# A change to a kernel

A Trainium2 kernel in raw Bass. Each change is traced through the code before it is run; then its result is given, and at the end why.

## The inputs

From the reference program:

~~~python
kernel_name = 'mk_decoder_preln_d1_seqx_r2_f0b5b6'
~~~

The reference program's inputs, by name, type and shape:

~~~text
x: float32 [2, 2048, 512]
ctx_1024: float32 [2, 77, 512]
L0_attn_W_q: float32 [512, 512]
L0_attn_W_k: float32 [512, 512]
L0_attn_W_v: float32 [512, 512]
L0_attn_W_o: float32 [512, 512]
L0_ffn_weights: float32 [512, 512]
L0_ffn_scale: float32 [512]
L0_ffn_bias: float32 [512]
~~~

## The kernel

This version passes the check below. Parts that the changes do not touch are left out, as marked.

~~~python
from contextlib import ExitStack
import numpy as np
import concourse.bass as bass
from concourse import mybir
F32 = mybir.dt.float32
F16 = mybir.dt.float16
ALU = mybir.AluOpType
ACT = mybir.ActivationFunctionType
AX_X = mybir.AxisListType.X
P = 128
B, S, D = 2, 2048, 512
H = 16
DK = D // H
T = 77
NTOK = B * S
CH = D // P
BLK = 512
TB = BLK // P
NBLK = NTOK // BLK
WS = 64.0
EPS = 1e-5
CLIP = 100.0
SM_SCALE = 1.0 / float(np.sqrt(np.float32(DK)))
KT = S // P
UQ = 1024
NU = B * H * S // UQ
# ... lines 27 to 35 stand in the diff
        return
    eng.wait_ge(sem, count)
def apart(eng, passed, *waits):
    for sem, c in waits:
        after(eng, sem, c)
    eng.sem_inc(passed)
def decoder_layer(nc, x, ctx_in, wq, wk, wv, wo, wf, fscale, fbias, ident_in, cos_in, sin_in, out):
    r_scr = nc.dram_tensor("r_scr", (2, UQ), F32, kind="Internal").ap()
    q_scr = nc.dram_tensor("q_scr", (B, 2, D, S), F16, kind="Internal").ap()
    k_scr = nc.dram_tensor("k_scr", (B, 2, D, S), F16, kind="Internal").ap()
    att_scr = nc.dram_tensor("att_scr", (B, D, S), F32, kind="Internal").ap()
    x_t = x.rearrange("b (n t p) d -> b n p t d", t=TB, p=P)
    x_s = x.rearrange("b (n t p) d -> b n p t d", t=TBLK // P, p=P)
    out_s = out.rearrange("b (n t p) d -> b n p t d", t=TBLK // P, p=P)
    with ExitStack() as top:
        def sb(name, shape, dt, st=top):
            return st.enter_context(nc.sbuf_tensor(name, shape, dt))
        def sem(name, st=top):
            return st.enter_context(nc.semaphore(name))
# ... lines 55 to 69 stand in the diff
        ctxr = sb("ctxr", [T, B, 2, D], F16)
# ... lines 71 to 128 stand in the diff
        self.fsc, self.fbi = fsc, fbi
        self.ctx_in, self.w_dram, self.fscale, self.fbias = ctx_in, (wo, wf), fscale, fbias
        self.sb, self.st = sb, st
        self.w_in = [sem(f"late_w_in{i}", st) for i in range(2)]
        self.c_in, self.sc_in = sem("c_in", st), sem("sc_in", st)
        self.signed = sem("signed", st)
        self.turned = sem("late_turned", st)
        self.hi_done, self.lo_done = sem("late_hi", st), sem("late_lo", st)
        self.c_hi = sem("c_hi", st)
        self.jobs = [("wo", c) for c in range(CH)] + [("ctx", b) for b in range(B)] + [("wf", c) for c in range(CH)]
        self.bank0, self.nbank = 0, 6
    def buffers(self, st):
        self.wraw = self.sb("late_wraw", [P, 2, CH, D], F32, st)
        self.craw = self.sb("craw", [T, B, D], F32, st)
    def bank(self, j):
        return self.bank0 + j % self.nbank
    def dst(self, j, half):
        m, c = self.jobs[j]
        if m == "wo":
            return self.wT["wo"][:, half, c, :]
        if m == "wf":
            return self.wfT[:, c, :]
        return self.ctxT[:, c, half, :, :]
    def src(self, j):
        bank = self.ps[:, self.bank(j), :]
        return bank.rearrange("p (c t) -> p c t", c=CH)[:, :, 0:T] if self.jobs[j][0] == "ctx" else bank
    def load(self, sp):
        for i, w in enumerate(self.w_dram):
            sp.dma_start(self.wraw[:, i, :, :], w.rearrange("(o p) i -> p o i", p=P)).then_inc(self.w_in[i], 16)
        sp.dma_start(self.craw[:, :, :], self.ctx_in.rearrange("b t d -> t b d")).then_inc(self.c_in, 16)
        for t, w in ((self.fsc, self.fscale), (self.fbi, self.fbias)):
            sp.dma_start(t[:, :], w.rearrange("(a d) -> a d", a=1).broadcast_to([P, D])).then_inc(self.sc_in, 16)
    def turn(self, pe):
        ps, ident = self.ps, self.ident
        for j, (m, c) in enumerate(self.jobs):
# ... lines 164 to 172 left out
            for o in range(CH):
                if m == "ctx":
                    ins = pe.transpose(ps[:, self.bank(j), o * P:o * P + T], self.craw[:, c, o * P:(o + 1) * P], ident[0:T, 0:T])
                else:
                    ins = pe.transpose(ps[:, self.bank(j), o * P:(o + 1) * P], self.wraw[:, 0 if m == "wo" else 1, o, c * P:(c + 1) * P],
                                       ident[:, :])
            ins.then_inc(self.turned, 1)
    def high(self, act):
        for j, (m, _) in enumerate(self.jobs):
            act.wait_ge(self.turned, j + 1)
            act.activation(self.dst(j, 0), self.src(j), ACT.Copy, scale=1.0 if m == "wf" else WS).then_inc(self.hi_done, 1)
    def early(self, act, dve):
        if act is not None:
            act.wait_ge(self.c_in, 16)
            for b in range(B):
                act.activation(self.ctxr[:, b, 0, :], self.craw[:, b, :], ACT.Copy, scale=WS).then_inc(self.c_hi, 1)
        if dve is not None:
            dve.wait_ge(self.w_in[1], 16)
            dve.tensor_scalar(self.wraw[:, 1, :, :], self.wraw[:, 1, :, :], 0.0, 0.5, ALU.is_ge, ALU.subtract).then_inc(self.signed, 1)
# ... lines 192 to 195 left out
            dve.tensor_scalar(self.fsc[:, :], self.fsc[:, :], 2.0, None, ALU.mult)
    def low(self, dve):
        for j, (m, _) in enumerate(self.jobs):
# ... lines 199 to 207 stand in the diff
        mv = sb("mv", [P, TB, 2], F32, st)
        var = sb("var", [P, TB], F32, st)
        std = sb("std", [P, TB], F32, st)
        rstd = sb("rstd", [P, TB], F32, st)
# ... lines 212 to 217 stand in the diff
        var_ok = sem("var_ok", st)
        std_ok = sem("std_ok", st)
        rstd_ok = sem("rstd_ok", st)
        normed = sem("normed", st)
        turned = sem("turned1", st)
# ... lines 223 to 231 left out
        stored = [sem(f"stored{i}", st) for i in range(2)]
        vps = sem("vps", st)
        v_ok = sem("v_ok", st)
        dve_passed = sem("dve_passed", st)
# ... lines 236 to 241 stand in the diff
            with eng.Fori(1, NBLK // 2) as i:
                for b in range(B):
                    body(i, b)
# ... lines 245 to 250 stand in the diff
                        g = NT * n + o
                        m, c0 = columns(o)
                        scr = (q_scr, k_scr)[m]
                        for half, ok in ((0, phi), (1, plo)):
                            sp.wait_ge(ok, g + 1)
                            sp.dma_start(scr[b, half, c0:c0 + P, bass.ds(i * BLK, BLK)],
                                         pair[:, o % 2, half, :]).then_inc(stored[o % 2], 16)
                def load(i, b):
                    n = 2 * i + b
                    sp.wait_ge(normed, TB * (n - 1))
                    sp.dma_start(xin[:, b, :, :], x_t[b, i]).then_inc(x_in[b], 16)
                with sp.Fori(0, NBLK // 2 - 1) as i:
# ... lines 263 to 275 stand in the diff
                def variance(i, b):
                    n = 2 * i + b
                    apart(dve, dve_passed, (stats, TB * (n + 1)))
                    for t in range(TB):
                        dve.bn_aggr(mv[:, t, :], stat[:, t, :]).then_inc(aggr, 1)
                    dve.wait_ge(aggr, TB * (n + 1))
# ... lines 282 to 286 left out
                def normalise(i, b, t):
# ... lines 288 to 290 left out
                    dve.tensor_scalar(xh[:, t, :], xin[:, b, t, :], mv[:, t, 0:1], rstd[:, t:t + 1],
                                      ALU.subtract, ALU.mult).then_inc(normed, 1)
# ... lines 293 to 298 left out
                def low(i, b):
                    n = 2 * i + b
# ... lines 301 to 307 stand in the diff
                            g, q = NT * n + o, NT // 2 * n + o // 2
                            dve.wait_ge(raw_ok, g + 1)
                            after(dve, phi, g - 3)
                            after(dve, plo, g - 3)
                            dve.tensor_tensor(prod[:, o // 2 % 2, EC, :], raw[:, o % 4, :], cos[:, bass.ds(i * BLK, BLK)],
                                              ALU.mult).then_inc(ec_ok, 1)
                        if 2 <= o < NT + 2:
# ... lines 315 to 320 left out
                            dve.tensor_tensor(prod[:, r // 2 % 2, into, :], prod[:, r // 2 % 2, into, :], prod[:, r // 2 % 2, other, :],
                                              ALU.add if e else ALU.subtract).then_inc(ro_ok, 1)
                        if o >= 3:
                            r = o - 3
                            dve.wait_ge(phi, NT * n + r + 1)
                            dve.tensor_tensor(pair[:, r % 2, 1, :], prod[:, r // 2 % 2, (EC, OC)[r % 2], :], pair[:, r % 2, 0, :],
                                              ALU.subtract).then_inc(plo, 1)
# ... lines 328 to 337 stand in the diff
                    rope(i - 1, 1, (i, 1))
                    low(i, 1)
                    rope(i, 0, None if last else (i + 1, 0))
# ... lines 341 to 347 stand in the diff
                    n = 2 * i + b
                    pe.wait_ge(normed, TB * (n + 1))
                    for c in range(CH):
                        g = CH * n + c
                        after(pe, xhi, g - 1)
                        after(pe, xlo, g - 1)
                        for t in range(TB):
                            ins = pe.transpose(ps[:, c % 2, t * P:(t + 1) * P], xh[:, t, c * P:(c + 1) * P], ident[:, :])
                        ins.then_inc(turned, 1)
                def three(dst, lhs, rhs):
                    k = 0
                    for c in range(CH):
                        for a, r in ((0, 0), (0, 1), (1, 0)):
# ... lines 361 to 390 stand in the diff
                    n = 2 * i + b
                    act.wait_ge(var_ok, n + 1)
                    act.activation(std[:, :], var[:, :], ACT.Sqrt).then_inc(std_ok, 1)
                def high(i, b):
                    n = 2 * i + b
                    after(act, vps, TB * (n - 1))
                    for c in range(CH):
                        act.wait_ge(turned, CH * n + c + 1)
                        act.activation(xT[:, b, 0, c, :], ps[:, c % 2, :], ACT.Copy).then_inc(xhi, 1)
                def split(g, o):
                    act.wait_ge(ro_ok, g + 1)
# ... lines 402 to 408 stand in the diff
                        act.wait_ge(proj, g + 1)
                        after(act, prod_ok, 3 * (NT // 2 * n + o // 2 - 1))
                        after(act, ec_ok, NT // 2 * n + o // 2 - 1)
                        act.activation(raw[:, o % 4, :], ps[:, 2 + o % 2, :], ACT.Copy, scale=1.0 / WS).then_inc(raw_ok, 1)
                        if o >= 2:
                            split(g - 2, o - 2)
                        if o == 6 and following:
                            root(*following)
# ... lines 417 to 429 stand in the diff
                    evacuate(i - 1, 1, (i, 1))
                    high(i, 1)
                    evacuate(i, 0, None if last else (i + 1, 0))
# ... lines 433 to 439 stand in the diff
                def body(i, b):
                    n = 2 * i + b
                    for o in range(0, NT, 2):
                        g, q = NT * n + o, NT // 2 * n + o // 2
                        even, odd = raw[:, o % 4, :], raw[:, o % 4 + 1, :]
                        apart(pool, pool_passed, (raw_ok, g + 1), (ro_ok, g - 2))
                        pool.tensor_tensor(prod[:, o // 2 % 2, ES, :], even, sin[:, bass.ds(i * BLK, BLK)], ALU.mult).then_inc(prod_ok, 1)
                        apart(pool, pool_passed, (raw_ok, g + 2), (phi, g - 2), (plo, g - 2))
# ... lines 448 to 491 stand in the diff
        d8_in = sem("d8_in", st)
        r8_ok = sem("r8_ok", st)
        r8_out = sem("r8_out", st)
        rb_in = sem("rb_in", st)
# ... lines 496 to 504 stand in the diff
            with eng.Fori(1, NHEAD // 2 - 1) as it:
                for s in range(ITER):
# ... lines 507 to 514 stand in the diff
        with nc.Block() as block:
            @block.gpsimd
            def _(pool):
                pool.memset(ones[:, :], 1.0).then_inc(init, 1)
                pool.wait_ge(init, 1)
                pool.memset(ks[MR:MR + 1, :, :], 1.0).then_inc(init, 1)
                pool.wait_ge(init, 2)
                def step(it, s):
                    k, u = s % KT, UNITS * it + s // KT
                    if k in POOL_TILES[1:]:
                        n = POOL_TILES.index(k)
                        pool.wait_ge(ex, ITER * it + s + 1)
# ... lines 527 to 530 left out
                        else:
                            after(pool, ps_p, NPA * u + n - 1)
                            first = acc
                        pool.tensor_tensor(acc, first, pr[:, s % NP, :], ALU.add).then_inc(ps_p, 1)
# ... lines 535 to 554 stand in the diff
                    sp.wait_ge(r8_ok, u + 1)
                    sp.dma_start(r_scr[p].rearrange("(p e) -> p e", p=P), r8[:, :]).then_inc(r8_out, 16)
                    sp.wait_ge(r8_out, 16 * (u + 1))
                    for j in range(4):
                        sp.dma_start(rb[j * DK:(j + 1) * DK, :],
                                     r_scr[p:p + 1, j * QB:(j + 1) * QB].broadcast_to([DK, QB])).then_inc(rb_in, 16)
                def store_att(b, i, w):
                    u = UNITS * (H // 2 * b + i) + w
                    par, uh = w // UH, w % UH
                    invert(u, w % 2)
                    sp.wait_ge(on_ok, u + 1)
                    for j in range(4):
# ... lines 567 to 592 stand in the diff
                        heads(b, i, False)
                    heads(b, H // 2 - 1, b == B - 1)
                sp.wait_ge(at_out, 64 * NU)
# ... lines 596 to 629 stand in the diff
                        ins = pe.matmul(ps[:, SC + 2 * (s % 2) + j, :], ks[:, par, k * P:(k + 1) * P], qs[:, par, q0:q0 + 512],
                                        start=True, stop=True)
                    ins.then_inc(sc, 1)
                def values(it, s):
                    g = ITER * it + s
                    par, k = head_of(s), s % KT
                    if s % HS == 0:
                        pe.wait_ge(v_copied, 2 * it + par + 1)
# ... lines 638 to 640 left out
                    for j in range(4):
                        ins = pe.matmul(ps[DK * j:DK * j + DK, OV, 0:QB], vh[:, par, k, :], pr[:, s % NP, j * QB:(j + 1) * QB],
                                        start=(k == 0), stop=(k == KT - 1), skip_group_check=True,
                                        tile_position=(0, DK * j))
                    if k not in POOL_TILES:
                        ins = row_sums(pr[:, s % NP, :])
                    ins.then_inc(pv, 1)
# ... lines 648 to 651 left out
                def row_sums(p):
                    for j in range(4):
                        ins = pe.matmul(ps[DK * j:DK * j + DK, OV, QB:2 * QB], ones[:, :], p[:, j * QB:(j + 1) * QB],
                                        start=False, stop=False, skip_group_check=True, tile_position=(0, DK * j))
                    return ins
# ... lines 657 to 675 stand in the diff
                def evacuate(u, p):
                    act.wait_ge(rs_all, u)
                    after(act, on_ok, u - 2)
                    act.activation(od[:, p, :], ps[:, OV, :], ACT.Copy).then_inc(od_ok, 1)
                def copy(it, par):
                    apart(act, passed, (pv, HS * (2 * it + par - 1)))
                    act.activation(vh[:, par, :, :], v_all[:, 2 * it + par, :, :], ACT.Copy).then_inc(v_copied, 1)
# ... lines 683 to 698 left out
                late.early(act, None)
                sweep(act, step)
                evacuate(NU, 1)
# ... lines 702 to 733 stand in the diff
                    after(dve, r8_out, 16 * (u - 1))
                    dve.reciprocal(r8[:, :], d8[:, :]).then_inc(r8_ok, 1)
                def normalise(it, w):
                    u = UNITS * it + w + 1
                    dve.wait_ge(rb_in, 64 * u)
# ... lines 739 to 755 stand in the diff
                late.low(dve)
                normalise(NHEAD // 2 - 1, 3)
def tail(nc, sb, sem, ps, wT, wfT, ctxT, ctxr, ident, fsc, fbi, x_s, att_scr, out_s):
    TT = TBLK // P
    NB = NTOK // TBLK
    G = 4
    HC = CH // 2
    with ExitStack() as st:
        xin = sb("xin3", [P, 2, TT, D], F32, st)
# ... lines 765 to 779 left out
        x_in = [sem(f"x_in3{p}", st) for p in range(2)]
# ... lines 781 to 783 left out
        turned = {g: sem(f"turned_{g}", st) for g in "BD"}
# ... lines 785 to 797 left out
        A_BANK, C_BANK, D_BANK, H_BANK = 6, 4, 4, 0
        T_BANK = {"D": 0, "B": 2}
        SPLITS = ((0, 0), (1, 0), (0, 1))
        class Slot:
            def __init__(self, k, r):
                self.k, self.r = k, r
# ... lines 804 to 817 left out
        with nc.Block() as block:
            @block.sync
            def _(sp):
                def load_attention(sl, off):
                    if blk := sl.block(off):
                        m, b, i, _ = blk
# ... lines 824 to 827 left out
                def load_x(sl, off):
                    if blk := sl.block(off):
                        m, b, i, _ = blk
# ... lines 831 to 837 left out
                def body(sl):
                    load_attention(sl, -2)
                    load_x(sl, -2)
                    store(sl)
# ... lines 842 to 887 left out
                        tiles("D", D_BANK, m, lambda t: [(xT2[:, a, c, t * P:(t + 1) * P], wfT[:, c, :])
                                                         for c in range(CH) for a in (0, 1)])
# ... lines 890 to 911 left out
                def high(g, sl, off, dst):
                    if not (blk := sl.block(off)):
                        return
                    for c in range(HC):
                        act.wait_ge(turned[g], HC * blk[0] + c + 1)
                        act.activation(dst[:, 0, 2 * c:2 * c + 2, :], ps[:, T_BANK[g] + c, :].rearrange("p (a t) -> p a t", a=2),
                                       ACT.Copy).then_inc(t_hi[g], 1)
# ... lines 919 to 940 left out
                def low(g, sl, off, dst):
                    if not (blk := sl.block(off)):
                        return
                    for c in range(HC):
                        dve.wait_ge(t_hi[g], HC * blk[0] + c + 1)
                        dve.tensor_tensor(dst[:, 1, 2 * c:2 * c + 2, :], ps[:, T_BANK[g] + c, :].rearrange("p (a t) -> p a t", a=2),
                                          dst[:, 0, 2 * c:2 * c + 2, :], ALU.subtract).then_inc(t_lo[g], 1)
# ... lines 948 to 986 left out
                            dve.wait_ge(tile["D"], TT * m + t + 1)
                            dve.tensor_tensor(y[:, b, t, :], ps[:, D_BANK + t, :], fsc[:, :], ALU.mult).then_inc(taken["D"], 1)
# ... lines 989 to 1000 left out
                def body(sl):
                    attention(sl, -1)
                    if blk := sl.block(3):
                        m, b, i, ring = blk
                        for t in range(TT):
                            n = TT * m + t
                            pool.wait_ge(taken["D"], n + 1)
                            pool.tensor_tensor(y[:, b, t, :], y[:, b, t, :], fbi[:, :], ALU.add).then_inc(biased, 1)
                            apart(pool, pool_passed, (biased, n + 1))
                            pool.tensor_scalar(y[:, b, t, :], y[:, b, t, :], CLIP, -CLIP, ALU.min, ALU.max).then_inc(clipped, 1)
                            pool.wait_ge(clipped, n + 1)
                            pool.tensor_tensor(y[:, b, t, :], y[:, b, t, :], xr[:, ring, t, :], ALU.add).then_inc(final, 1)
# ... lines 1013 to 1018 left out
    ident = np.eye(P, dtype=f)
# ... lines 1020 to 1038 left out
~~~

## The check

Each version is built for the chip and then run in the instruction-level simulator with its race detector on. The run must end, and the outputs must be finite and agree with the reference within bounds. A version can fail by a data race, a semaphore race, a deadlock, NaN or inf, wrong values, a read of memory that it has not written, or a refusal by the build. The simulator fills memory that was never written with NaN and refuses most reads of bytes that still belong to an earlier tile. The race detector takes semaphore waits and drains, with what follows from them, as order. Queue order serves between TensorE's matmuls and transposes, except in the row-tile case below; on another engine it does not order a compute instruction's write after an earlier compute instruction's read, whatever the distance. It also counts as data races, when nothing orders them, two engines on one PSUM bank and 32-partition quadrant, reads included; two matmuls from different row tiles of one tiling mode into one bank and quadrant; and two Pool instructions in which different Q7 cores both read or both write the same 16 partitions, the cores being counted from each operand's start partition. A wait on an engine's compute instruction covers its earlier compute instructions. Most reads of SBUF or PSUM bytes last written under another tensor's name are refused, padding included.

## Change 1, to the kernel above

~~~diff
--- before.py
+++ after.py
@@ -27,9 +27,15 @@
 NSTEP = NU * KT
 SR = 3 * DK
 MR = SR
-AHEAD = 22
+AHEAD = 24
 NP = 8
 POOL_TILES = (0, 1, 3, 4, 6, 7, 9, 10, 12, 13)
+UH = S // UQ
+QT = UQ // P
+KB = S // 512
+HS = UH * KT
+ITER = 2 * HS
+UNITS = ITER // KT
 TBLK = 256
 def after(eng, sem, count):
     if isinstance(count, int) and count <= 0:
@@ -55,15 +61,8 @@
         ps = top.enter_context(nc.psum_tensor("ps", [P, 8, 512], F32))
         ident = sb("ident", [P, P], F32)
         v_all = sb("v_all", [P, B * H, KT, DK], F32)
-        with ExitStack() as st:
-            wT = {m: sb(f"{m}T", [P, 2, CH, D], F16, st) for m in ("wq", "wk", "wv")}
-            cos = sb("cos", [P, S], F32, st)
-            sin = sb("sin", [P, S], F32, st)
-            xin = sb("xin", [P, 2, TB, D], F32, st)
-            tab_in = sem("tab_in", st)
-            x_in = [sem(f"x_in{i}", st) for i in range(2)]
-            weights(nc, sb, sem, ps, wT, ident, cos, sin, xin, tab_in, x_in, wq, wk, wv, x_t, ident_in, cos_in, sin_in)
-            project(nc, sb, sem, ps, wT, ident, v_all, cos, sin, xin, tab_in, x_in, x_t, q_scr, k_scr)
+        mxs = Maxima(sb, sem, ps, ident, q_scr, k_scr, top)
+        project(nc, sb, sem, ps, ident, v_all, mxs, x_t, (wq, wk, wv), ident_in, cos_in, sin_in, q_scr, k_scr)
         wT = {"wo": sb("woT", [P, 2, CH, D], F16)}
         wfT = sb("wfT", [P, CH, D], F16)
         ctxT = sb("ctxT", [P, B, 2, CH, T], F16)
@@ -71,58 +70,46 @@
         fsc = sb("fsc", [P, D], F32)
         fbi = sb("fbi", [P, D], F32)
         late = late_weights(sb, sem, ps, wT, wfT, ctxT, ctxr, ident, fsc, fbi, ctx_in, wo, wf, fscale, fbias, top)
-        attend(nc, sb, sem, ps, ident, v_all, q_scr, k_scr, r_scr, att_scr, late)
+        attend(nc, sb, sem, ps, v_all, mxs, r_scr, att_scr, late)
         tail(nc, sb, sem, ps, wT, wfT, ctxT, ctxr, ident, fsc, fbi, x_s, att_scr, out_s)
-def weights(nc, sb, sem, ps, wT, ident, cos, sin, xin, tab_in, x_in, wq, wk, wv, x_t, ident_in, cos_in, sin_in):
-    with ExitStack() as st:
-        wraw = sb("wraw", [P, 3, CH, D], F32, st)
-        w_in = [sem(f"w_in{i}", st) for i in range(3)]
-        id_in = sem("id_in", st)
-        turned = sem("turned", st)
-        hi_done = sem("hi_done", st)
-        lo_done = sem("lo_done", st)
-        NB = 8
-        mats = ("wq", "wk", "wv")
-        jobs = [(m, c) for m in range(3) for c in range(CH)]
-        def dst(j, half):
-            m, c = jobs[j]
-            return in_order(m, wT[mats[m]][:, half, c, :], "p (e r) -> p e r")
-        def src(j):
-            return in_order(jobs[j][0], ps[:, j % NB, :], "p (r e) -> p e r")
-        def in_order(m, a, pattern):
-            return a.rearrange(pattern, e=2) if m < 2 else a
-        with nc.Block() as block:
-            @block.sync
-            def _(sp):
-                sp.dma_start(ident[:, :], ident_in).then_inc(id_in, 16)
-                for i, w in enumerate((wq, wk, wv)):
-                    sp.dma_start(wraw[:, i, :, :], w.rearrange("(o p) i -> p o i", p=P)).then_inc(w_in[i], 16)
-                for b in range(B):
-                    sp.dma_start(xin[:, b, :, :], x_t[b, 0]).then_inc(x_in[b], 16)
-                sp.dma_start(cos[:, :], cos_in).then_inc(tab_in, 16)
-                sp.dma_start(sin[:, :], sin_in).then_inc(tab_in, 16)
-            @block.tensor
-            def _(pe):
-                pe.wait_ge(id_in, 16)
-                for j, (m, c) in enumerate(jobs):
-                    if c == 0:
-                        pe.wait_ge(w_in[m], 16)
-                    if j >= NB:
-                        pe.wait_ge(hi_done, j - NB + 1)
-                        pe.wait_ge(lo_done, j - NB + 1)
-                    for o in range(CH):
-                        ins = pe.transpose(ps[:, j % NB, o * P:(o + 1) * P], wraw[:, m, o, c * P:(c + 1) * P], ident[:, :])
-                    ins.then_inc(turned, 1)
-            @block.scalar
-            def _(act):
-                for j in range(len(jobs)):
-                    act.wait_ge(turned, j + 1)
-                    act.activation(dst(j, 0), src(j), ACT.Copy, scale=WS).then_inc(hi_done, 1)
-            @block.vector
-            def _(dve):
-                for j in range(len(jobs)):
-                    dve.wait_ge(hi_done, j + 1)
-                    dve.scalar_tensor_tensor(dst(j, 1), src(j), WS, dst(j, 0), ALU.mult, ALU.subtract).then_inc(lo_done, 1)
+class Weights:
+    BANKS = (2, 3, 4, 5, 6, 7)
+    def __init__(self, sb, sem, ps, ident, raw, dram, st):
+        self.T = [sb(f"w{m}T", [P, 2, CH, D], F16, st) for m in "qkv"]
+        self.ps, self.ident, self.raw, self.dram = ps, ident, raw, dram
+        self.w_in = [sem(f"w_in{i}", st) for i in range(3)]
+        self.turned = sem("w_turned", st)
+        self.hi_done = sem("w_hi", st)
+        self.lo_done = sem("w_lo", st)
+    def in_order(self, m, a, pattern):
+        return a.rearrange(pattern, e=2) if m < 2 else a
+    def dst(self, m, c, half):
+        return self.in_order(m, self.T[m][:, half, c, :], "p (e r) -> p e r")
+    def src(self, m, c):
+        return self.in_order(m, self.ps[:, self.bank(m, c), :], "p (r e) -> p e r")
+    def bank(self, m, c):
+        return self.BANKS[(CH * m + c) % len(self.BANKS)]
+    def load(self, sp, m):
+        sp.dma_start(self.raw[m], self.dram[m].rearrange("(o p) i -> p o i", p=P)).then_inc(self.w_in[m], 16)
+    def turn(self, pe, m):
+        pe.wait_ge(self.w_in[m], 16)
+        for c in range(CH):
+            j = CH * m + c
+            after(pe, self.hi_done, j - len(self.BANKS) + 1)
+            after(pe, self.lo_done, j - len(self.BANKS) + 1)
+            for o in range(CH):
+                ins = pe.transpose(self.ps[:, self.bank(m, c), o * P:(o + 1) * P], self.raw[m][:, o, c * P:(c + 1) * P],
+                                   self.ident[:, :])
+            ins.then_inc(self.turned, 1)
+    def high(self, act, m):
+        for c in range(CH):
+            act.wait_ge(self.turned, CH * m + c + 1)
+            act.activation(self.dst(m, c, 0), self.src(m, c), ACT.Copy, scale=WS).then_inc(self.hi_done, 1)
+    def low(self, dve, m):
+        for c in range(CH):
+            dve.wait_ge(self.hi_done, CH * m + c + 1)
+            dve.scalar_tensor_tensor(self.dst(m, c, 1), self.src(m, c), WS, self.dst(m, c, 0), ALU.mult, ALU.subtract)\
+                .then_inc(self.lo_done, 1)
 class late_weights:
     def __init__(self, sb, sem, ps, wT, wfT, ctxT, ctxr, ident, fsc, fbi, ctx_in, wo, wf, fscale, fbias, st):
         self.ps, self.wT, self.wfT, self.ctxT, self.ctxr, self.ident = ps, wT, wfT, ctxT, ctxr, ident
@@ -199,9 +186,12 @@
             if m != "wf":
                 dve.wait_ge(self.hi_done, j + 1)
                 dve.scalar_tensor_tensor(self.dst(j, 1), self.src(j), WS, self.dst(j, 0), ALU.mult, ALU.subtract).then_inc(self.lo_done, 1)
-def project(nc, sb, sem, ps, wT, ident, v_all, cos, sin, xin, tab_in, x_in, x_t, q_scr, k_scr):
+def project(nc, sb, sem, ps, ident, v_all, mxs, x_t, w_dram, ident_in, cos_in, sin_in, q_scr, k_scr):
     NT = 2 * CH
     with ExitStack() as st:
+        cos = sb("cos", [P, S], F32, st)
+        sin = sb("sin", [P, S], F32, st)
+        xin = sb("xin", [P, 2, TB, D], F32, st)
         xh = sb("xh", [P, TB, D], F32, st)
         xT = sb("xT", [P, 2, 2, CH, BLK], F16, st)
         stat = sb("stat", [P, TB, 6], F32, st)
@@ -212,6 +202,10 @@
         raw = sb("raw", [P, 4, BLK], F32, st)
         prod = sb("prod", [P, 2, 4, BLK], F32, st)
         EC, OS, OC, ES = range(4)
+        wt = Weights(sb, sem, ps, ident, (prod[:, 0, :, :], prod[:, 1, :, :], raw[:, :, :]), w_dram, st)
+        id_in = sem("id_in", st)
+        tab_in = sem("tab_in", st)
+        x_in = [sem(f"x_in{i}", st) for i in range(2)]
         pair = sb("pair", [P, 2, 2, BLK], F16, st)
         stats = sem("stats", st)
         aggr = sem("aggr", st)
@@ -236,6 +230,10 @@
         pool_passed = sem("pool_passed", st)
         def columns(o):
             return o // CH, (o % 2) * (D // 2) + (o % CH) // 2 * P
+        def v_bank(t, last):
+            return t % 2 if last else 6 + t % 2
+        def steps_beside(o):
+            return range(2 * (o - 1), 2 * o) if 1 <= o <= AHEAD // 2 else ()
         def loop(eng, body):
             for b in range(B):
                 body(0, b)
@@ -245,6 +243,14 @@
         with nc.Block() as block:
             @block.sync
             def _(sp):
+                sp.dma_start(ident[:, :], ident_in).then_inc(id_in, 16)
+                wt.load(sp, 0)
+                sp.dma_start(xin[:, 0, :, :], x_t[0, 0]).then_inc(x_in[0], 16)
+                wt.load(sp, 1)
+                sp.dma_start(xin[:, 1, :, :], x_t[1, 0]).then_inc(x_in[1], 16)
+                wt.load(sp, 2)
+                sp.dma_start(cos[:, :], cos_in).then_inc(tab_in, 16)
+                sp.dma_start(sin[:, :], sin_in).then_inc(tab_in, 16)
                 def body(i, b):
                     n = 2 * i + b
                     for o in range(NT):
@@ -263,13 +269,18 @@
                     for b in range(B):
                         load(i + 1, b)
                         body(i, b)
-                for b in range(B):
-                    body(NBLK // 2 - 1, b)
+                body(NBLK // 2 - 1, 0)
+                for o in range(2):
+                    sp.wait_ge(stored[o], 16 * NT * (NBLK - 1))
+                mxs.load(sp, 0, 0, 0)
+                mxs.load(sp, 0, 0, 1)
+                body(NBLK // 2 - 1, 1)
+                mxs.store_max(sp, (0, 0))
+                sp.wait_ge(mxs.m_in[0], 16)
                 for o in range(2):
                     sp.wait_ge(stored[o], 16 * NT * NBLK)
             @block.vector
             def _(dve):
-                dve.wait_ge(tab_in, 32)
                 def statistics(i, b, t):
                     dve.wait_ge(x_in[b], 16 * (i + 1))
                     dve.bn_stats(stat[:, t, :], xin[:, b, t, :]).then_inc(stats, 1)
@@ -301,7 +312,7 @@
                     for c in range(CH):
                         dve.wait_ge(xhi, CH * n + c + 1)
                         dve.tensor_tensor(xT[:, b, 1, c, :], ps[:, c % 2, :], xT[:, b, 0, c, :], ALU.subtract).then_inc(xlo, 1)
-                def rope(i, b, following):
+                def rope(i, b, following, beside=None):
                     n = 2 * i + b
                     for o in range(NT + 3):
                         if o % 2 == 0 and o < NT:
@@ -328,10 +339,20 @@
                         if following:
                             for do in norm_steps[o]:
                                 do(*following)
+                        if beside:
+                            beside(o)
+                def first_maxima(o):
+                    for s in steps_beside(o):
+                        mxs.reduce(dve, 0, s)
+                        mxs.negate(dve, 0, s)
+                wt.low(dve, 0)
                 norm(0, 0)
                 low(0, 0)
+                wt.low(dve, 1)
                 norm(0, 1)
                 low(0, 1)
+                wt.low(dve, 2)
+                dve.wait_ge(tab_in, 32)
                 rope(0, 0, (1, 0))
                 def two(i, last):
                     low(i, 0)
@@ -341,7 +362,9 @@
                 with dve.Fori(1, NBLK // 2 - 1) as i:
                     two(i, False)
                 two(NBLK // 2 - 1, True)
-                rope(NBLK // 2 - 1, 1, None)
+                rope(NBLK // 2 - 1, 1, None, first_maxima)
+                for o in range(NT + 3, NT + TB + 1):
+                    first_maxima(o)
             @block.tensor
             def _(pe):
                 def turn(i, b):
@@ -361,30 +384,48 @@
                             ins = pe.matmul(dst, lhs(a, c), rhs(r, c), start=(k == 0), stop=(k == 3 * CH - 1))
                             k += 1
                     return ins
-                def multiply(i, b):
+                def multiply(i, b, beside=None):
                     n = 2 * i + b
                     pe.wait_ge(xlo, CH * (n + 1))
                     for o in range(NT):
                         g = NT * n + o
                         m, c0 = columns(o)
-                        w = wT[("wq", "wk")[m]]
+                        w = wt.T[m]
                         after(pe, raw_ok, g - 1)
                         three(ps[:, 2 + o % 2, :], lambda a, c: w[:, a, c, c0:c0 + P],
                               lambda r, c: xT[:, b, r, c, :]).then_inc(proj, 1)
+                        if beside:
+                            beside(o)
                     for t in range(TB):
                         g = TB * n + t
                         after(pe, v_ok, g - 1)
-                        three(ps[:, 6 + t % 2, :], lambda a, c: xT[:, b, a, c, t * P:(t + 1) * P],
-                              lambda r, c: wT["wv"][:, r, c, :]).then_inc(vps, 1)
+                        three(ps[:, v_bank(t, beside), :], lambda a, c: xT[:, b, a, c, t * P:(t + 1) * P],
+                              lambda r, c: wt.T[2][:, r, c, :]).then_inc(vps, 1)
+                        if beside:
+                            beside(NT + t)
+                def first_maxima(o):
+                    for s in steps_beside(o):
+                        if s == 0:
+                            pe.wait_ge(v_ok, TB * (NBLK - 1))
+                        for j in range(2):
+                            mxs.scores(pe, 0, s, j)
+                        mxs.turn_max(pe, 0, s)
+                pe.wait_ge(id_in, 16)
+                wt.turn(pe, 0)
                 turn(0, 0)
+                wt.turn(pe, 1)
                 turn(0, 1)
+                wt.turn(pe, 2)
+                pe.wait_ge(wt.hi_done, 3 * CH)
+                pe.wait_ge(wt.lo_done, 3 * CH)
                 multiply(0, 0)
                 with pe.Fori(1, NBLK // 2) as i:
                     turn(i, 0)
                     multiply(i - 1, 1)
                     turn(i, 1)
                     multiply(i, 0)
-                multiply(NBLK // 2 - 1, 1)
+                multiply(NBLK // 2 - 1, 1, first_maxima)
+                first_maxima(NT + TB)
             @block.scalar
             def _(act):
                 def root(i, b):
@@ -402,7 +443,7 @@
                     if not (isinstance(g, int) and g < 2):
                         act.wait_ge(stored[o % 2], 16 * (g - o % 2))
                     act.activation(pair[:, o % 2, 0, :], prod[:, o // 2 % 2, (EC, OC)[o % 2], :], ACT.Copy).then_inc(phi, 1)
-                def evacuate(i, b, following):
+                def evacuate(i, b, following, last=False):
                     n = 2 * i + b
                     for o in range(NT):
                         g = NT * n + o
@@ -417,13 +458,16 @@
                     for t in range(TB):
                         act.wait_ge(vps, TB * n + t + 1)
                         act.activation(v_all[:, b * H:(b + 1) * H, i * TB + t, :],
-                                       ps[:, 6 + t % 2, :].rearrange("p (h d) -> p h d", h=H), ACT.Copy, scale=1.0 / WS).then_inc(v_ok, 1)
+                                       ps[:, v_bank(t, last), :].rearrange("p (h d) -> p h d", h=H), ACT.Copy, scale=1.0 / WS).then_inc(v_ok, 1)
                         if t < 2:
                             split(NT * (n + 1) - 2 + t, NT - 2 + t)
+                wt.high(act, 0)
                 root(0, 0)
                 high(0, 0)
+                wt.high(act, 1)
                 root(0, 1)
                 high(0, 1)
+                wt.high(act, 2)
                 evacuate(0, 0, (1, 0))
                 def two(i, last):
                     high(i, 0)
@@ -433,7 +477,7 @@
                 with act.Fori(1, NBLK // 2 - 1) as i:
                     two(i, False)
                 two(NBLK // 2 - 1, True)
-                evacuate(NBLK // 2 - 1, 1, None)
+                evacuate(NBLK // 2 - 1, 1, None, True)
             @block.gpsimd
             def _(pool):
                 pool.wait_ge(tab_in, 32)
@@ -448,44 +492,117 @@
                         pool.tensor_tensor(prod[:, o // 2 % 2, OS, :], odd, sin[:, bass.ds(i * BLK, BLK)], ALU.mult).then_inc(prod_ok, 1)
                         pool.tensor_tensor(prod[:, o // 2 % 2, OC, :], odd, cos[:, bass.ds(i * BLK, BLK)], ALU.mult).then_inc(prod_ok, 1)
                 loop(pool, body)
-def attend(nc, sb, sem, ps, ident, v_all, q_scr, k_scr, r_scr, att_scr, late):
-    UH = S // UQ
-    QT = UQ // P
-    KB = S // 512
-    HS = UH * KT
+def head_of(s):
+    return (s // HS) % 2
+def exists(it, s):
+    return not (isinstance(it, int) and ITER * it + s >= NSTEP)
+class Maxima:
+    BANKS = (4, 5, 7)
+    TURN_AT = 4
+    def __init__(self, sb, sem, ps, ident, q_scr, k_scr, st):
+        self.ps, self.ident, self.q_scr, self.k_scr = ps, ident, q_scr, k_scr
+        self.qs = sb("qs", [MR + 1, 2, S], F16, st)
+        self.ks = sb("ks", [MR + 1, 2, S], F16, st)
+        self.rmax = sb("rmax", [P, QT, KB], F32, st)
+        self.m8 = sb("m8", [P, QT], F32, st)
+        self.mrow = sb("mrow", [QT, P], F16, st)
+        self.qk_in = [sem(f"qk_in{i}", st) for i in range(2)]
+        self.mx = sem("mx", st)
+        self.md = sem("md", st)
+        self.m_all = sem("m_all", st)
+        self.m_t = sem("m_t", st)
+        self.m_r = sem("m_r", st)
+        self.m_in = [sem(f"m_in{i}", st) for i in range(2)]
+    def bank(self, i):
+        return self.BANKS[(i + (i >= self.TURN_AT)) % 3]
+    def load(self, sp, b, i, par):
+        EH = DK // 2
+        for scr, stack, halves in ((self.q_scr, self.qs, (0, 1, 0)), (self.k_scr, self.ks, (0, 0, 1))):
+            for r, half in enumerate(halves):
+                for e in range(2):
+                    r0 = r * DK + e * EH
+                    sp.dma_start(stack[r0:r0 + EH, par, :], scr[b, half, bass.ds(e * (D // 2) + (2 * i + par) * EH, EH), :])\
+                        .then_inc(self.qk_in[par], 16)
+    def store_max(self, sp, v):
+        it, w = v
+        u = 4 * it + w
+        par, uh = w // UH, w % UH
+        sp.wait_ge(self.m_r, u + 1)
+        sp.dma_start(self.qs[MR:MR + 1, par, uh * UQ:(uh + 1) * UQ], self.mrow[:, :]).then_inc(self.m_in[par], 16)
+    def scores(self, pe, it, s, j):
+        if not exists(it, s):
+            return
+        par, uh, k = head_of(s), (s // KT) % UH, s % KT
+        if s % HS == 0 and j == 0:
+            pe.wait_ge(self.qk_in[par], 192 * (it + 1 + (0 if s < ITER else 1)))
+        idx = 2 * k + j
+        qt, kb = idx // KB, idx % KB
+        u = UNITS * it + s // KT
+        if idx == self.TURN_AT + 2:
+            after(pe, self.m_r, u)
+        if idx in (self.TURN_AT, self.TURN_AT + 1):
+            after(pe, self.md, 2 * KT * u + idx - 1)
+        else:
+            after(pe, self.md, 2 * KT * u + idx - 2)
+        q0 = uh * UQ + qt * P
+        pe.matmul(self.ps[:, self.bank(idx), :], self.qs[0:SR, par, q0:q0 + P], self.ks[0:SR, par, kb * 512:(kb + 1) * 512],
+                  start=True, stop=True).then_inc(self.mx, 1)
+    def turn_max(self, pe, it, s):
+        if s % KT != self.TURN_AT // 2 - 1:
+            return
+        v = 4 * it + s // KT
+        if isinstance(v, int) and (v == 0 or v > NU):
+            return
+        pe.wait_ge(self.m_all, v)
+        after(pe, self.md, 2 * KT * v + (self.TURN_AT - 2 if exists(it, s) else 0))
+        pe.transpose(self.ps[0:QT, self.BANKS[self.TURN_AT % 3], 0:P], self.m8[:, :], self.ident[:, :]).then_inc(self.m_t, 1)
+    def reduce(self, dve, it, s):
+        if not exists(it, s):
+            return
+        a = ITER * it + s
+        u = 4 * it + s // KT
+        if s % KT == 0:
+            after(dve, self.m_all, u)
+        for j in range(2):
+            idx = 2 * (s % KT) + j
+            dve.wait_ge(self.mx, 2 * a + j + 1)
+            dve.tensor_reduce(self.rmax[:, idx // KB, idx % KB:idx % KB + 1], self.ps[:, self.bank(idx), :], AX_X, ALU.max).then_inc(self.md, 1)
+        if s % KT == KT - 1:
+            dve.wait_ge(self.md, 2 * a + 2)
+            after(dve, self.m_t, u)
+            dve.tensor_reduce(self.m8[:, :], self.rmax[:, :, :], AX_X, ALU.max).then_inc(self.m_all, 1)
+    def negate(self, dve, it, s):
+        if s % KT != self.TURN_AT // 2 - 1:
+            return
+        v = 4 * it + s // KT
+        if isinstance(v, int) and (v == 0 or v > NU):
+            return
+        dve.wait_ge(self.m_t, v)
+        q = s // KT - 2
+        if q >= 0:
+            dve.wait_ge(self.m_in[q // UH], 16 * (UH * it + q % UH + 1))
+        dve.tensor_scalar(self.mrow[:, :], self.ps[0:QT, self.BANKS[self.TURN_AT % 3], 0:P], -1.0, None, ALU.mult).then_inc(self.m_r, 1)
+def attend(nc, sb, sem, ps, v_all, mxs, r_scr, att_scr, late):
     QB = UQ // 4
     NPA = len(POOL_TILES) - 1
-    ITER = 2 * HS
     NHEAD = B * H
-    UNITS = ITER // KT
+    qs, ks = mxs.qs, mxs.ks
     with ExitStack() as st:
         late.buffers(st)
-        qs = sb("qs", [MR + 1, 2, S], F16, st)
-        ks = sb("ks", [MR + 1, 2, S], F16, st)
         vh = sb("vh", [P, 2, KT, DK], F32, st)
         ones = sb("ones", [P, DK], F32, st)
         psum_p = sb("psum_p", [P, 2, UQ], F32, st)
         pr = sb("pr", [P, NP, UQ], F32, st)
-        rmax = sb("rmax", [P, QT, KB], F32, st)
-        m8 = sb("m8", [P, QT], F32, st)
-        mrow = sb("mrow", [QT, P], F16, st)
         od = sb("od", [P, 2, 2 * QB], F32, st)
         d8 = sb("d8", [P, UQ // P], F32, st)
         r8 = sb("r8", [P, UQ // P], F32, st)
         rb = sb("rb", [P, QB], F32, st)
         on = sb("on", [P, QB], F32, st)
-        qk_in = [sem(f"qk_in{i}", st) for i in range(2)]
         init = sem("init", st)
         v_copied = sem("v_copied", st)
         sc = sem("sc", st)
         ex = sem("ex", st)
         pv = sem("pv", st)
-        mx = sem("mx", st)
-        md = sem("md", st)
-        m_all = sem("m_all", st)
-        m_t = sem("m_t", st)
-        m_r = sem("m_r", st)
-        m_in = [sem(f"m_in{i}", st) for i in range(2)]
         ps_p = sem("ps_p", st)
         rs_all = sem("rs_all", st)
         od_ok = sem("od_ok", st)
@@ -496,9 +613,7 @@
         on_ok = sem("on_ok", st)
         at_out = sem("at_out", st)
         passed = sem("passed", st)
-        SC, MX, OV, MISC = 0, 4, 6, 7
-        def head_of(s):
-            return (s // HS) % 2
+        SC, OV = 0, 6
         def sweep(eng, step):
             for s in range(ITER):
                 step(0, s)
@@ -507,8 +622,6 @@
                     step(it, s)
             for s in range(ITER):
                 step(NHEAD // 2 - 1, s)
-        def exists(it, s):
-            return not (isinstance(it, int) and ITER * it + s >= NSTEP)
         def adds(tiles, it, s):
             upto = sum(1 for k in tiles if k <= s % KT)
             return (len(tiles) - 1) * (UNITS * it + s // KT) + (max(1, upto - 1) if upto else 0)
@@ -535,20 +648,6 @@
                 sweep(pool, step)
             @block.sync
             def _(sp):
-                def load(b, i, par):
-                    EH = DK // 2
-                    for scr, stack, halves in ((q_scr, qs, (0, 1, 0)), (k_scr, ks, (0, 0, 1))):
-                        for r, half in enumerate(halves):
-                            for e in range(2):
-                                r0 = r * DK + e * EH
-                                sp.dma_start(stack[r0:r0 + EH, par, :], scr[b, half, bass.ds(e * (D // 2) + (2 * i + par) * EH, EH), :])\
-                                    .then_inc(qk_in[par], 16)
-                def store_max(v):
-                    it, w = v
-                    u = 4 * it + w
-                    par, uh = w // UH, w % UH
-                    sp.wait_ge(m_r, u + 1)
-                    sp.dma_start(qs[MR:MR + 1, par, uh * UQ:(uh + 1) * UQ], mrow[:, :]).then_inc(m_in[par], 16)
                 def invert(u, p):
                     sp.wait_ge(od_ok, u + 1)
                     sp.dma_start(d8[:, :], od[0:P:DK, p, QB:2 * QB]).then_inc(d8_in, 16)
@@ -567,26 +666,23 @@
                         q0 = uh * UQ + j * QB
                         sp.dma_start(att_scr[b, bass.ds((2 * i + par) * DK, DK), q0:q0 + QB],
                                      on[j * DK:(j + 1) * DK, :]).then_inc(at_out, 16)
-                load(0, 0, 0)
-                load(0, 0, 1)
-                store_max((0, 0))
                 late.load(sp)
                 def heads(b, i, last):
                     base = H // 2 * b + i
                     nb, ni = (b + 1, 0) if isinstance(i, int) and i + 1 == H // 2 else (b, i + 1)
-                    store_max((base, 1))
+                    mxs.store_max(sp, (base, 1))
                     store_att(b, i, 0)
-                    store_max((base, 2))
+                    mxs.store_max(sp, (base, 2))
                     if not last:
                         sp.wait_ge(sc, ITER * base + HS)
-                        load(nb, ni, 0)
+                        mxs.load(sp, nb, ni, 0)
                     store_att(b, i, 1)
-                    store_max((base, 3))
+                    mxs.store_max(sp, (base, 3))
                     store_att(b, i, 2)
                     if not last:
-                        store_max((base + 1, 0))
+                        mxs.store_max(sp, (base + 1, 0))
                         sp.wait_ge(sc, ITER * base + 2 * HS)
-                        load(nb, ni, 1)
+                        mxs.load(sp, nb, ni, 1)
                     store_att(b, i, 3)
                 for b in range(B):
                     with sp.Fori(0, H // 2 - 1) as i:
@@ -596,34 +692,11 @@
             @block.tensor
             def _(pe):
                 pe.wait_ge(init, 2)
-                def maxima(it, s):
-                    if not exists(it, s):
-                        return
-                    a = ITER * it + s
-                    par, uh, k = head_of(s), (s // KT) % UH, s % KT
-                    if s % HS == 0:
-                        pe.wait_ge(qk_in[par], 192 * (it + 1 + (0 if s < ITER else 1)))
-                    for j in range(2):
-                        idx = 2 * k + j
-                        qt, kb = idx // KB, idx % KB
-                        after(pe, md, 2 * a + j - 1)
-                        q0 = uh * UQ + qt * P
-                        pe.matmul(ps[:, MX + j, :], qs[0:SR, par, q0:q0 + P], ks[0:SR, par, kb * 512:(kb + 1) * 512],
-                                  start=True, stop=True).then_inc(mx, 1)
-                def turn_max(it, s):
-                    if s % KT != 1:
-                        return
-                    v = 4 * it + s // KT
-                    if isinstance(v, int) and (v == 0 or v > NU):
-                        return
-                    pe.wait_ge(m_all, v)
-                    after(pe, m_r, v - 1)
-                    pe.transpose(ps[0:QT, MISC, 0:P], m8[:, :], ident[:, :]).then_inc(m_t, 1)
                 def scores(it, s):
                     g = ITER * it + s
                     par, uh, k = head_of(s), (s // KT) % UH, s % KT
                     if k == 0:
-                        pe.wait_ge(m_in[par], 16 * (UH * it + uh + 1))
+                        pe.wait_ge(mxs.m_in[par], 16 * (UH * it + uh + 1))
                     after(pe, ex, g - 1)
                     for j in range(2):
                         q0 = uh * UQ + j * 512
@@ -657,19 +730,17 @@
                 def step(it, s):
                     scores(it, s)
                     sa = s + AHEAD
-                    maxima(it, sa)
-                    turn_max(it, sa)
+                    mxs.scores(pe, it, sa, 0)
                     if s >= 1:
                         values(it, s - 1)
                     elif not (isinstance(it, int) and it == 0):
                         values(it - 1, ITER - 1)
-                for s in range(AHEAD):
-                    maxima(0, s)
-                    turn_max(0, s)
+                    mxs.scores(pe, it, sa, 1)
+                    mxs.turn_max(pe, it, sa)
                 sweep(pe, step)
                 values(NHEAD // 2 - 1, ITER - 1)
                 pe.wait_ge(ex, NSTEP)
-                pe.wait_ge(md, 2 * NSTEP)
+                pe.wait_ge(mxs.md, 2 * NSTEP)
                 late.turn(pe)
             @block.scalar
             def _(act):
@@ -702,32 +773,6 @@
                 late.high(act)
             @block.vector
             def _(dve):
-                def maxima(it, s):
-                    if not exists(it, s):
-                        return
-                    a = ITER * it + s
-                    u = 4 * it + s // KT
-                    if s % KT == 0:
-                        after(dve, m_all, u)
-                    for j in range(2):
-                        idx = 2 * (s % KT) + j
-                        dve.wait_ge(mx, 2 * a + j + 1)
-                        dve.tensor_reduce(rmax[:, idx // KB, idx % KB:idx % KB + 1], ps[:, MX + j, :], AX_X, ALU.max).then_inc(md, 1)
-                    if s % KT == KT - 1:
-                        dve.wait_ge(md, 2 * a + 2)
-                        after(dve, m_t, u)
-                        dve.tensor_reduce(m8[:, :], rmax[:, :, :], AX_X, ALU.max).then_inc(m_all, 1)
-                def negate(it, s):
-                    if s % KT != 2:
-                        return
-                    v = 4 * it + s // KT
-                    if isinstance(v, int) and (v == 0 or v > NU):
-                        return
-                    dve.wait_ge(m_t, v)
-                    q = s // KT - 2
-                    if q >= 0:
-                        dve.wait_ge(m_in[q // UH], 16 * (UH * it + q % UH + 1))
-                    dve.tensor_scalar(mrow[:, :], ps[0:QT, MISC, 0:P], -1.0, None, ALU.mult).then_inc(m_r, 1)
                 def invert(it, w):
                     u = UNITS * it + w + 1
                     dve.wait_ge(d8_in, 16 * u)
@@ -739,17 +784,14 @@
                     after(dve, at_out, 64 * (u - 1))
                     dve.tensor_tensor(on[:, :], od[:, w % 2, 0:QB], rb[:, :], ALU.mult).then_inc(on_ok, 1)
                 def step(it, s):
-                    maxima(it, s + AHEAD)
-                    negate(it, s + AHEAD)
+                    mxs.reduce(dve, it, s + AHEAD)
+                    mxs.negate(dve, it, s + AHEAD)
                     for at, do in ((5, invert), (9, normalise)):
                         if s % KT == at:
                             if s >= KT:
                                 do(it, s // KT - 1)
                             elif not (isinstance(it, int) and it == 0):
                                 do(it - 1, UNITS - 1)
-                for s in range(AHEAD):
-                    maxima(0, s)
-                    negate(0, s)
                 late.early(None, dve)
                 sweep(dve, step)
                 invert(NHEAD // 2 - 1, 3)
~~~

### Trace

1. Hunks in order.
 - AHEAD goes from 22 to 24, and UH, QT, KB, HS, ITER, UNITS become module constants (2, 8, 4, 32, 64, 4).
 - The `weights` block is replaced by class `Weights` in `project`. It uses PSUM banks 2-7 and stages in `prod` and `raw`.
 - `Maxima` owns qs, ks, rmax, m8, mrow and their semaphores at `top`.
 - `project` gains the input DMAs, interleaved weight turns, an early head load, the first 24 maxima steps, and V banks 0/1 in the last block.
 - Maxima banks become 4, 5, 7 (were 4, 5), with the max transpose in bank 5 (was 7). `negate` moves from `s % KT == 2` to 1.
 - `attend` loses its prologue, and its PE step puts `values` between the two score matmuls.

2. Space. `project` holds wT 24576, cos+sin 16384, xin 16384, xh 8192, xT 16384, raw 8192, prod 16384 and pair 4096 bytes, which is 110592. `top` holds v_all 65536, ident 512, qs+ks 16384 and about 416 more, which is 82848. Together that is about 193.6 KB against the roughly 208 KiB (212992) that the Trainium skill's SBUF page calls usable. `attend` keeps its sum. `tail` now carries 16.8 KB more over a base near 106 KB; most of its buffers are left out, so that total cannot be formed.

3. Weight staging. Each of `prod[:, 0, :, :]`, `prod[:, 1, :, :]` and `raw[:, :, :]` is [128,4,512], the old wraw slice. Can ACT overwrite `raw` while PE still transposes from it? `wt.high(act, 2)` waits `turned` up to 12 before `evacuate(0,0)`. Pool and DVE write `prod` only after `raw_ok`, which follows that wait. The DMA writes precede PE's `wait_ge(self.w_in[m], 16)`. Names stay `prod` and `raw`, so no foreign bytes are read.

4. Weight banks. j=0..3 use banks 2-5, j=4..7 use 6,7,2,3, and j=8..11 use 4,5,6,7. j=6 waits hi/lo 1 (j=0, bank 2) and j=11 waits 6 (j=5, bank 7). ACT and DVE readers of one bank are separated by DVE's `hi_done` wait. `multiply(0,0)` writes banks 2, 3, 6, 7 after both reach 12, which also covers wt.T for PE.

5. Startup cycle? PE: turn W0, turn(0,0), W1, turn(0,1), W2. ACT: high W0, root, high, and so on in the same order. DVE: low W0, norm, low, and so on. W1's j=6 needs lo_done 1, already issued by DVE before norm(0,0). W2's j=11 needs lo_done 6, from `wt.low(dve, 1)`, which precedes norm(0,1). DVE reads cos only after its `tab_in` wait. Nothing circular appears.

6. Early head load. SP has issued bodies n=0..6, then waits each stored at 16·8·7=896. Per body and parity there are 4 tiles × 2 halves × 16 = 128, so 896 is the full total with nothing newer in flight. n=6 is b=0, i=3, so all of batch 0 is in scratch; heads 0 and 1 are batch 0. Body n=7 writes batch 1 only. The load makes 12 DMAs, 192 per parity, and PE waits 192. Parity 1 may stay in flight past the block, but its PE reader waits at sa=32.

7. Last block banks. `steps_beside` covers o=1..12, hence steps 0..23. PE calls o=0..7, 8..11, then 12. DVE calls 0..10, then 11 and 12. Both match AHEAD=24. Step 0 waits v_ok 28, so ACT has left bank 7. The V tiles in banks 0/1 come after `xlo` 32, which follows xhi. t=2 waits v_ok 29, i.e. tile t=0 read. Banks are disjoint from 4, 5, 7.

8. Does the interleave deadlock? PE at o=1 waits for qk_in, hence stored n=6, hence plo n=6. DVE's rope n=6 lies before rope n=7, and ACT's splits for n=6 need vps n=6, already issued. Middle trip, DVE o=5: phi r=2 comes from ACT at o=4 after proj o=4, which PE issued before beside(4). Late trip, DVE o=9: phi r=6 comes after vps t=0, issued before beside(8). DVE o=10: phi r=7 needs vps t=1, issued before beside(9), and ro r=7 from DVE o=9. At s=17 PE waits m_all 1 (DVE step 15, o=8) and md 34 (step 16). DVE then waits m_t 1 after reducing step 17. No loop closes. SP issues body n=7 before `store_max`, so pair buffers drain.

9. Maxima bank rotation by idx: 0:4, 1:5, 2:7, 3:4, turn:5, 4:7, 5:4, 6:5, 7:7, ..., 30:5, 31:7. That is 33 uses, a multiple of three. Ordinary idx waits md base+idx-2, covering idx-3. idx 4 needs idx 2 read (base+3) and idx 5 needs idx 3 read (base+4); both use idx-1. idx 6 waits m_r ≥ u, the negate of the transpose. The transpose waits md 32v+2, covering idx 1. Across units idx 1 waits 32u-1, covering idx 30. All same-bank PE and DVE accesses are ordered.

10. Does the final transpose meet `late.turn`, whose banks 0-5 include 5? PE's ending waits ex and md only, not m_r. However, unit 63's scores at s=48 wait m_in[1]=16·32, and that DMA follows SP's `wait_ge(self.m_r, 64)`. The negate read is therefore ordered before late's bank 5.

11. Steady state with the new offset. Negates fall at sa=33, 49, 65, 81, i.e. s=9, 25, 41, 57, with q=0..3. s=25 waits unit 1's store; SP reaches it after the previous unit 3's store_att, normalised at s=9. s=41 waits unit 2's store, behind unit 0's normalise at s=25. s=57 waits unit 3's store, behind unit 1's at s=41 and sc≥32. Each predecessor is earlier in DVE order. mrow is rewritten only after its DMA, and m8 only after `after(dve, self.m_t, u)`.

12. Reloading qs/ks parity 0 waits sc 64·it+32. By then PE is past sa=55, and parity 0 maxima ended at sa=31. It is needed at sa=64 (s=40). Parity 1 reloads at sc 64·(it+1) and is needed at the next s=8, before unit 3's normalise at s=9, which SP awaits only after the load. These hold.

13. First touches in `attend`: scores wait m_in[0] 16, filled in `project`. The Pool memset of ks row 96 does not overlap the rows 0-95 being loaded. `values` between score matmuls writes bank 6 only, so neither row tiles nor accumulation groups mix. DVE operands stay one PSUM input with legal SBUF outputs.

14. Weighing. No fault was found. The riskiest new access is the max transpose sharing bank 5, closed by `after(pe, self.m_r, u)`, the `md` wait in `turn_max`, and for `late.turn` by the m_in chain of step 10. Residual doubt lies in `tail` space and the left-out lines of norm and values. The forecast is that this version would pass.

Verdict before the run: it passes the check (chance of passing: 84 in 100).

### Result

The version passed the check.

## Why change 1 passed

A near version failed with a data race:

~~~text
PsumBankConflict: PSUM bank conflict (core 0): PE WRITE(ps) and the earlier Activation READ(ps) both use PSUM bank 7, partitions 0-31, and nothing orders them: the earlier instruction is Activation instruction #192 and engine PE is only synchronized with Activation instructions through #190.
Prior Instruction I-2766 : ACT Activation wait:S[vps]>=28 out=[dt.float32@v_all_set+480:[[16384, 128], [512, 16], [1, 32]]] in=[dt.float32@ps_set+3584:[[4096, 128], [1, 512]], 0, 0.015625, 0] func=ActivationFunctionType.Copy  update:S[v_ok]++1
[cut]
~~~

From that version to this one:

~~~diff
--- before.py
+++ after.py
@@ -406,4 +406,6 @@
                 def first_maxima(o):
                     for s in steps_beside(o):
+                        if s == 0:
+                            pe.wait_ge(v_ok, TB * (NBLK - 1))
                         for j in range(2):
                             mxs.scores(pe, 0, s, j)
~~~

The easiest place to break is PSUM bank 7 at the handover from the V tiles to the early maxima. In block n=6, V tile t=3 goes to bank `6 + t % 2` = 7. Activation copies it out and raises `v_ok` to 28. `Maxima.BANKS = (4, 5, 7)` sends idx 2, the first matmul of maxima step 1, to bank 7. PE issues it inside `multiply(NBLK // 2 - 1, 1, first_maxima)` at o=1, before any V wait of that block.

Other waits do not reach that copy. The last V wait of n=6 is `v_ok` 26, and `raw_ok` 56 precedes the V copies. The `qk_in` wait reaches, through `stored` and `phi`, only the split after t=1, which is likely Activation #190.

The near version lacks `pe.wait_ge(v_ok, TB * (NBLK - 1))`. Its message names PE's write against Activation #192, the copy with `S[vps]>=28`, on bank 7, with PE synchronized only through #190. The added wait is for 4·7 = 28, exactly that copy. In the last block the V tiles use banks 0 and 1, so they do not return to bank 7. The rule that two engines on one bank and quadrant need an order comes from the message, and the PSUM page of the Trainium skill states it too.

On a chip. No chip run of this version is shown, and a pass in the simulator leaves that open.

The trace in hindsight. Step 7 decided it: "Step 0 waits v_ok 28, so ACT has left bank 7." Step 14 instead ranked bank 5 as riskiest, while the near run broke on bank 7.

Step 2 is false in "16.8 KB more over a base near 106 KB": the printed `top` tensors were 88992 bytes before, and 105792 with the added 16800. Step 12 is false in "PE is past sa=55": `sc` 32 comes from `scores` at s=31, ahead of `mxs.scores` for sa=55, so only sa=54 is assured. Parity 0 ended at 31, so the conclusion stands.

The pass settles that `tail` fits and that the left-out lines of `norm` cause no failure in the check.

To carry over. When work of a later phase is moved beside the last block of an earlier one, list the PSUM banks it reuses and check that its engine waits for the last copy out of each, since waits on earlier copies or on other outputs may stop short of it.
